# A change to a kernel

A Trainium2 kernel in raw Bass. Each change is traced through the code before it is run; then its result is given, and at the end why.

## The inputs

From the reference program:

~~~python
kernel_name = 'mk_gnn_preln_d4_gnn_r32_34ef06'
~~~

The reference program's inputs, by name, type and shape:

~~~text
x: float32 [3125, 256]
src: int32 [53125]
dst: int32 [53125]
edge_attr_4: float32 [53125, 4]
edge_attr_64: float32 [53125, 64]
L0_gnn_gamma: float32 [256]
L0_gnn_beta: float32 [256]
L0_gnn_W1: float32 [256, 256]
L0_gnn_a_src1: float32 [4, 64]
L0_gnn_a_dst1: float32 [4, 64]
L0_gnn_b1: float32 [256]
L0_gnn_W2: float32 [256, 256]
L0_gnn_a_src2: float32 [8, 32]
L0_gnn_a_dst2: float32 [8, 32]
L0_gnn_b2: float32 [256]
L0_gnn_Wu: float32 [512, 256]
L0_gnn_bu: float32 [256]
L1_gnn_mlp_w: float32 [5, 512, 256]
L1_gnn_mlp_b: float32 [5, 256]
L1_gnn_ew1: float32 [5, 1, 128]
L1_gnn_ew2: float32 [5, 3, 128]
L1_gnn_bn_g: float32 [5, 256]
L1_gnn_bn_b: float32 [5, 256]
L2_gnn_W: float32 [256, 256]
L2_gnn_b: float32 [256]
L3_gnn_W1: float32 [256, 576]
L3_gnn_b1: float32 [256]
L3_gnn_W2: float32 [256, 256]
L3_gnn_b2: float32 [256]
L3_gnn_W_ih: float32 [768, 256]
L3_gnn_b_ih: float32 [768]
L3_gnn_W_hh: float32 [768, 256]
L3_gnn_b_hh: float32 [768]
~~~

## The kernel

This version passes the check below. Parts that the changes do not touch are left out, as marked.

~~~python
from contextlib import ExitStack
import numpy as np
import concourse.bass as bass
from concourse import mybir
F32 = mybir.dt.float32
F16 = mybir.dt.float16
BF16 = mybir.dt.bfloat16
I32 = mybir.dt.int32
U32 = mybir.dt.uint32
ALU = mybir.AluOpType
ACT = mybir.ActivationFunctionType
AX = mybir.AxisListType
ET = mybir.EngineType
P = 128
N = 3125
NT = -(-N // P)
NP = NT * P
D = 256
# ... lines 19 to 24 left out
S = GR * NB
# ... lines 26 to 42 left out
HW = 16
HD = 512
# ... lines 45 to 48 left out
KD = NP * NP
ZF = 2000
PLAN_CHUNKS = 20
ED = 64
PADSRC, PADDST = NP - 1, 4095
TRASH = 1024
EJ = EP // P
ENDS = 2
RJ = 16
REC = ED + ENDS
BIG = 1.0e30
EPS = 1e-5
LAYERS = 5
W = 400
NC = NP // W
assert NC * W == NP and NC % 2 == 0
# ... lines 65 to 69 left out
assert EJ * P == EP and EJ % (2 * RJ) == 0 and EP - E <= P and SL % BLANK == 0 and PADSRC * NP + PADDST < KD + TRASH
# ... lines 71 to 92 left out
def looped(engine, rounds, work):
    work(0)
    with engine.Fori(1, rounds) as i:
# ... lines 96 to 98 left out
def read_registers(nc, table, at, count, engine, top):
    _, values = nc.values_load_multi_w_load_instructions(
        table[0:1, bass.ds(at, count)], engines=[engine], min_val=0, max_val=top,
        skip_runtime_bounds_check_because="the table is clamped to this range when it is made")
    return values
def program(nc, a, out):
    top = ExitStack()
    with top:
        def sb(name, shape, dt, ctx=top):
            return ctx.enter_context(nc.sbuf_tensor(name, shape, dt))
        def ps(name, shape, dt, ctx):
            return ctx.enter_context(nc.psum_tensor(name, shape, dt))
        def sem(name, over_stages=False):
            handle = nc.alloc_semaphore(name=name)
            (lasting if over_stages else of_stage).append(handle)
            return handle
# ... lines 115 to 123 left out
        top.enter_context(nc.allow_non_contiguous_dma(reason="small tables and columns, once"))
# ... lines 125 to 127 left out
        ident = sb("ident", [P, P], F32)
        ident16 = sb("ident16", [P, P], F16)
# ... lines 130 to 135 left out
        group_table = sb("group_table", [1, GROUPS], I32)
        by_src_table = sb("by_src_table", [1, SL], I32)
        by_src_first = sb("by_src_first", [P, SL], F32)
        edge_place = sb("edge_place", [P, EJ], I32)
        src_step = sb("src_step", [P, S], I32)
# ... lines 141 to 148 left out
        early = top.enter_context(ExitStack())
        zeros = sb("zeros", [P, ZF], F32, early)
        waits_passed = sem("waits_passed", True)
        blank = sb("blank", [P, BLANK, REC], I32, early)
# ... lines 153 to 158 left out
        place_pre = sb("place_pre", [P, PRE], I32, early)
        number_pre = sb("number_pre", [P, PRE], F32, early)
        src_raw = sb("src_raw", [KP, KB, P], I32, early)
        dst_raw = sb("dst_raw", [KP, KB, P], I32, early)
# ... lines 163 to 167 left out
        src_all = sb("src_all", [P, EJ], I32, early)
# ... lines 169 to 172 left out
        step_dram = dram("step_dram", [S], I32)
# ... lines 174 to 176 left out
        rec_dram = dram("rec_dram", [SL * P + P, REC], I32)
        att_dram = dram("att_dram", [NP, ROW], F32)
        count_dram = dram("count_dram", [KD + TRASH, 1], F32)
        by_src = dram("by_src", [NP, NP], F16)
        with ExitStack() as ctx:
            iota_i = sb("iota_i", [P, P], I32, ctx)
            pidx_i = sb("pidx_i", [P, 1], I32, ctx)
            dst_i = sb("dst_i", [HP, HJ], I32, ctx)
            lo_i = sb("lo_i", [HP, HJ], I32, ctx)
            hi_i = sb("hi_i", [HP, HJ], I32, ctx)
# ... lines 187 to 195 left out
            with nc.Block() as block:
                @block.sync
                def _(sp):
# ... lines 199 to 205 left out
                    with sp.Fori(0, NZ) as z:
# ... lines 207 to 217 left out
                def _(dve):
# ... lines 219 to 225 left out
                    o.did(nc.vector.tensor_scalar(ident[:], iota_row[:], pidx[:, 0:1], None, ALU.is_equal))
# ... lines 227 to 234 left out
                    with dve.Fori(0, HJ // HB) as b:
# ... lines 236 to 249 left out
                def _(pe):
                    pe.wait_ge(hist_zero, 1)
                    pe.nop().then_inc(hots_used, 2)
                    with pe.Fori(0, HJ // HB) as b:
# ... lines 254 to 260 left out
        def scatter_early(pool, first, last):
            for c in range(2 * first, 2 * last):
                if c % 2 == 0:
                    pool.wait_ge(placed, c * 16)
                    pool.nop().then_inc(waits_passed, 1)
# ... lines 266 to 268 left out
        def norm_vector(dve, name, source):
            order, var_ready, root_ready, scales_ready = (sem(name + x) for x in ("_order", "_var_ready", "_root_ready", "_scales_ready"))
# ... lines 271 to 273 left out
            with dve.Fori(0, NT // 5) as i:
# ... lines 275 to 289 left out
            dve.nop().then_inc(var_ready, 1)
            dve.wait_ge(root_ready, 1)
            o.link(nc.vector.reciprocal(rstd[:], root))
            o.link(nc.vector.scalar_tensor_tensor(shift[:], mean, -1.0, rstd[:], ALU.mult, ALU.mult))
            dve.nop().then_inc(scales_ready, 1)
            return var_ready, root_ready, scales_ready
        def norm_root(act, var_ready, root_ready, scales_ready):
            act.wait_ge(var_ready, 1)
            nc.scalar.activation(norm_small[:, 3, :], norm_small[:, 2, :], ACT.Sqrt).then_inc(root_ready, 1)
            act.wait_ge(scales_ready, 1)
# ... lines 300 to 308 left out
        def apply_tiles(source, target, ready):
            for t in range(NT):
                nc.scalar.activation(target[:, t, :], source[:, t, :], ACT.Relu, bias=shift[:, t:t + 1], scale=rstd[:, t:t + 1]).then_inc(ready, 1)
        with_acc = top.enter_context(ExitStack())
        acc = sb("acc", [P, NT, ROW], F32, with_acc)
        with_h0 = top.enter_context(ExitStack())
# ... lines 315 to 320 left out
        with ExitStack() as ctx:
            col = sb("col", [NT, 8], F32, ctx)
            col_i = sb("col_i", [NT, 4], I32, ctx)
# ... lines 324 to 329 left out
            step_i = sb("step_i", [GR, NB], I32, ctx)
# ... lines 331 to 335 left out
            chunk_i = sb("chunk_i", [GR, NB], I32, ctx)
            table_i = sb("table_i", [GR, NB], I32, ctx)
            srcrow = sb("srcrow", [GR, NB, P], I32, ctx)
            dstrow = sb("dstrow", [GR, NB, P], I32, ctx)
# ... lines 340 to 348 left out
            edge_i = sb("edge_i", [P, EJ], I32, ctx)
# ... lines 350 to 355 left out
            tile_i = sb("tile_i", [NT, 1], I32, ctx)
            steps_bc = sb("steps_bc", [NT, P], F32, ctx)
            iota_s = sb("iota_s", [NT, SL], I32, ctx)
# ... lines 359 to 367 left out
            turned = [ps(f"turned{i}", [P, 512], F32, ctx) for i in range(4)]
# ... lines 369 to 376 left out
            with nc.Block() as block:
# ... lines 378 to 395 left out
                def _(pe):
# ... lines 397 to 402 left out
                    nc.tensor.matmul(few[0:GR, 96:96 + NT], first_bc[:, 0:GR], ident[0:NT, 0:NT], start=True, stop=True).then_inc(pe_few, 1)
                    n = 0
                    pe.wait_ge(key_ready, 1)
                    for b in range(KB):
                        t = nc.tensor.transpose(turned[n % 4][:, b * KP:(b + 1) * KP], key_row[:, b, :], ident[0:KP, 0:KP])
# ... lines 408 to 417 left out
                    for what, rows in (("src", src_f), ("dl", dl_row), ("last", last_row)):
                        pe.wait_ge(row_ready, 1 + n)
                        for b in range(NB):
                            t = nc.tensor.transpose(turned[n % 4][:, b * GR:(b + 1) * GR], rows[:, b, :], ident[0:GR, 0:GR])
                        t.then_inc(turned_ready, 1)
                        n += 1
                    for c in range(4):
                        pe.wait_ge(turned_used, n - 3)
                        for b in range(NB):
                            t = nc.tensor.transpose(turned[n % 4][:, b * GR:(b + 1) * GR], attrrow[:, b, :, c], ident[0:GR, 0:GR])
# ... lines 428 to 451 left out
                def _(dve):
# ... lines 453 to 455 left out
                    o.link(nc.vector.scalar_tensor_tensor(key_row[:], src_raw[:], float(NP), dst_raw[:], ALU.mult, ALU.add))
# ... lines 457 to 506 left out
                    nc.vector.tensor_copy(key_raw[:], turned[0][:, 0:CH]).then_inc(turned_used, 1)
# ... lines 508 to 573 left out
                    for n, target in enumerate(targets, 1):
                        dve.wait_ge(turned_ready, n + 1)
                        nc.vector.tensor_copy(target, turned[n % 4][:, 0:S]).then_inc(turned_used, 1)
# ... lines 577 to 588 left out
        with ExitStack() as ctx:
# ... lines 590 to 603 left out
            with nc.Block() as block:
                @block.vector
                def _(dve):
                    o = Order(dve, w_order)
                    dve.wait_ge(w_in, 160)
                    for k in range(2):
                        for n in range(2):
# ... lines 611 to 613 left out
                            at = HD + n * HW
                            o.did(nc.vector.tensor_copy(wall[:, k, at:at + 8].rearrange("p (h o) -> p h o", o=2),
                                                        score_w[:, k, n, 0:4].unsqueeze(2).broadcast_to([P, 4, 2])))
                            o.link(nc.vector.tensor_copy(wall[:, k, at + 8:at + 16], score_w[:, k, n, 4:12]))
# ... lines 618 to 655 left out
            with nc.Block() as block:
# ... lines 657 to 667 left out
                def _(pe):
                    def turn(t):
# ... lines 670 to 672 left out
                        for k in range(2):
                            m = nc.tensor.transpose(p_zT[t % 2][:, k, :], zs[:, t % 2, k * P:(k + 1) * P], ident[:])
# ... lines 675 to 709 left out
        with_h0.close()
        end_stage()
        def rounds(engine, work):
            for k in range(4):
                work(k, k, 0)
            with engine.Fori(1, GROUPS // 4 - 1) as i:
# ... lines 716 to 721 left out
        with ExitStack() as ctx:
# ... lines 723 to 725 left out
            with ExitStack() as inner:
                idx = [sb(f"idx{r}", [P, U], I32, inner) for r in range(4)]
                rows = [sb(f"rows{r}", [P, U, ROW], F32, inner) for r in range(4)]
                number = [sb(f"number{r}", [P, 4], F32, inner) for r in range(4)]
                place = [sb(f"place{r}", [P, 2, 2], I32, inner) for r in range(4)]
# ... lines 731 to 764 left out
                with nc.Block() as block:
                    @block.sync
                    def _(sp):
                        def work(g, k, i):
                            q = k % 2
                            first, n = PARTS[k]
                            if not (isinstance(g, int) and g < 2):
                                sp.wait_ge(keys_used, g - 1)
                                sp.nop().then_inc(waits_passed, 1)
# ... lines 774 to 784 left out
                    def _(act):
                        def indices(g, r):
                            nc.scalar.copy(idx[r][:], src_step[:, bass.ds(g * U, U)]).then_inc(idx_ready, 1)
                        def take_scores(g, r, i):
# ... lines 789 to 791 left out
                            nc.scalar.copy(scores[:].rearrange("p (u h) -> p u h", u=U), slots(r)).then_inc(scores_ready, 1)
                        def edge_hot(g, r):
# ... lines 794 to 801 left out
                            nc.scalar.activation(hot[r][:], away[:], ACT.Relu, bias=1.0, scale=-1.0).then_inc(hot_ready, 1)
# ... lines 803 to 807 left out
                        def work(j, k, i):
# ... lines 809 to 817 left out
                            if isinstance(j, int) and j == 3:
                                act.wait_ge(blank_ready, 2)
                                act.dma_start(rec_dram[0:SL * P, :].rearrange("(p n r) c -> p n (r c)", p=P, r=BLANK),
                                              blank[:].rearrange("p r c -> p (r c)").unsqueeze(1).broadcast_to([P, SL // BLANK, BLANK * REC])
# ... lines 822 to 831 left out
                    def _(pool):
# ... lines 833 to 836 left out
                        def pair(r, n, before):
                            pool.wait_ge(placed, before * 16)
                            pool.nop().then_inc(waits_passed, 1)
# ... lines 840 to 843 left out
                        def work(j, k, i):
# ... lines 845 to 849 left out
                            if ahead:
# ... lines 851 to 853 left out
                                pool.nop().then_inc(waits_passed, 1)
# ... lines 855 to 874 left out
                    def _(pe):
                        def turn(g):
# ... lines 877 to 879 left out
                            pe.nop().then_inc(waits_passed, 1)
                            nc.tensor.transpose(p_in[:], scores[:], ident[:]).then_inc(turned_in, 1)
                        def turn_back(g):
# ... lines 883 to 885 left out
                            nc.tensor.matmul(p_run[:].rearrange("p u h -> p (u h)"), run[:], ident[0:U * HW, 0:U * HW],
# ... lines 887 to 933 left out
                        with pe.Fori(1, GROUPS // 4 - 1) as i:
# ... lines 935 to 937 left out
                    def _(dve):
# ... lines 939 to 1098 left out
                        with dve.Fori(1, GROUPS // 4 - 1) as i:
# ... lines 1100 to 1112 left out
            with ExitStack() as inner:
# ... lines 1114 to 1123 left out
                with nc.Block() as block:
                    @block.gpsimd
                    def _(pool):
                        counts = count_dram[0:KD, :].rearrange("(n f) o -> n (f o)", f=NP)
# ... lines 1128 to 1131 left out
                    def _(dve):
# ... lines 1133 to 1138 left out
                        with dve.Fori(0, R) as i:
# ... lines 1140 to 1159 left out
                        o.link(TT(x_sb[:], x_sb[:], brow[:, HD:].unsqueeze(1).broadcast_to([P, NT, D]), ALU.add))
                    @block.scalar
                    def _(act):
                        def round_of(i):
                            for u in range(5):
                                act.wait_ge(neg_ready, i * 5 + u + 1)
                                nc.scalar.activation(neg[:, u, :], neg[:, u, :], ACT.Exp).then_inc(exp_ready, 1)
                            for u in range(5):
                                act.wait_ge(val_turned, 5 + i * 5 + u + 1)
                                nc.scalar.copy(valT[:, u], p_val[u % 2][:]).then_inc(valT_ready, 1)
                        looped(act, R, round_of)
                    @block.tensor
                    def _(pe):
                        pe.nop().then_inc(val_turned, 5)
                        def round_of(i):
                            for u in range(5):
                                t = i * 5 + u
                                pe.wait_ge(elu_ready, t + 1)
                                if u >= 2 or not is_first(i):
                                    pe.wait_ge(valT_ready, t - 1)
                                for k in range(4):
                                    m = nc.tensor.transpose(p_val[u % 2][:, k, :], val[:, u, k * P:(k + 1) * P], ident[:])
                                m.then_inc(val_turned, 1)
                                pe.wait_ge(valT_ready, t + 1)
                                if u >= 2 or not is_first(i):
                                    pe.wait_ge(x_added, t - 1)
                                for k in range(4):
                                    m = nc.tensor.matmul(p_uni[u % 2][:], valT[:, u, k, :], wu[:, k, :], start=(k == 0), stop=(k == 3))
                                m.then_inc(uni_ready, 1)
                        looped(pe, R, round_of)
        with_acc.close()
        early.close()
# ... lines 1192 to 1218 stand in the diff
                def _(act):
                    apply_tiles(x_sb, h1, s_applied)
                @block.sync
                def _(sp):
# ... lines 1223 to 1232 stand in the diff
                        if t >= 2:
                            pe.wait_ge(s_taken, t - 1)
                        pe.wait_ge(s_applied, t + 1)
                        for m in range(2):
                            k = nc.tensor.transpose(p_turn[t % 2][:, m, :], h1[:, t, m * P:(m + 1) * P], ident[:])
                        k.then_inc(s_turned, 1)
                    for t in range(NT):
                        pe.wait_ge(s_taken, NT + t - 1 if t else NT)
# ... lines 1241 to 1259 stand in the diff
            chunk_in = [sem(f"l_chunk_in{q}") for q in range(2)]
            def load_chunk(sp, l, i, q):
                sp.wait_ge(chunk_used, l * NC + i * 2 + q + 1)
                sp.nop().then_inc(waits_passed, 1)
                sp.dma_start(cbuf[q][:], by_src.rearrange("(k p) n -> p k n", p=P)[:, :, bass.ds((i * 2 + q) * W, W)]).then_inc(chunk_in[q], 16)
            def aggregate(pe, l, c, q):
                pe.wait_ge(chunk_in[q], l * (16 * NC // 2) + (c - q) * 8 + 16)
                for m in range(2):
                    pe.wait_ge(agg_ready, l * (2 * NC) + c * 2 + m + 1)
                    for k in range(NT):
                        nc.tensor.matmul(p_lo[m][:], parts[:, k, m, 1, :], cbuf[q][:, k, :], start=(k == 0), stop=(k == NT - 1))
# ... lines 1271 to 1276 stand in the diff
                    act.wait_ge(agg_ready, l * (2 * NC) + c * 2 + m + 1)
                    nc.scalar.mul(low_sb[m][:], p_lo[m][:], 1.0 / LO).then_inc(low_out, 1)
# ... lines 1279 to 1300 stand in the diff
                @block.gpsimd
                def _(pool):
                    edges = a["edges"].rearrange("(p j) c -> p j c", p=P)
                    def load(b):
                        pool.dma_start(records[b % 3][:], edges[:, b * RJ:(b + 1) * RJ, :]).then_inc(records_in[b % 3], 16)
                    load(0)
                    for b in range(EJ // RJ):
                        if b >= 2:
                            pool.wait_ge(records_out[(b + 1) % 3], (b + 1) // 3 * (16 * RJ))
                        if b + 1 < EJ // RJ:
                            load(b + 1)
                        pool.wait_ge(records_in[b % 3], b // 3 * 16 + 16)
                        for j in range(RJ):
                            at = b * RJ + j
                            nc.gpsimd.indirect_dma_start(
                                rec_dram, bass.IndirectOffsetOnAxis(ap=edge_place[:, at:at + 1].bitcast(U32), axis=0),
                                records[b % 3][:, j, :], None).then_inc(records_out[b % 3], 16)
                    for q in range(3):
                        pool.wait_ge(records_out[q], len(range(q, EJ // RJ, 3)) * (16 * RJ))
# ... lines 1320 to 1341 stand in the diff
                                pe.wait_ge(chunk_in[0], l * (16 * NC // 2) + 16)
                                pe.wait_ge(agg_ready, l * (2 * NC) + 2)
                            if k >= 0:
                                pe.wait_ge(low_ready, l * NT + k + 1)
# ... lines 1346 to 1370 stand in the diff
                        for m in range(2):
                            r = nc.scalar.activation(hT[:, m, own], hT[:, m, own], ACT.Relu, bias=bn_rs[:, 2, m:m + 1],
# ... lines 1373 to 1380 stand in the diff
                            if t < NT:
                                act.wait_ge(turned, l * NT + t + 1)
                                nc.scalar.activation(parts[:, t, :, 0, :], p_turn[t % 2][:], ACT.Copy, scale=dinv[:, t:t + 1]).then_inc(high_ready, 1)
# ... lines 1384 to 1398 stand in the diff
                    for m in range(2):
                        nc.scalar.activation(hT[:, m, :], hT[:, m, :], ACT.Identity, bias=bn_rs[:, 2, m:m + 1], scale=bn_rs[:, 1, m:m + 1])
                @block.vector
# ... lines 1402 to 1408 stand in the diff
                    o.begin(4)
                    with dve.Fori(0, LAYERS) as l:
                        o.enter(l)
                        for t in range(NT):
                            dve.wait_ge(high_ready, l * NT + t + 1)
                            if t >= 2:
                                dve.wait_ge(low_ready, l * NT + t - 1)
                            STT(rest[t % 2][:], p_turn[t % 2][:], dinv[:, t:t + 1], parts[:, t, :, 0, :], ALU.mult, ALU.subtract).then_inc(rest_ready, 1)
                        with dve.Fori(0, NC) as c:
                            sum_up(dve, l, c)
                        for c in range(NC):
                            for m in range(2):
                                if c % 2 == 0:
                                    dve.wait_ge(new_ready, l * (2 * NC) + c * 2 + 2 + 4) if m == 0 else None
                                n = min(W, N - c * W)
                                k = nc.vector.bn_stats(bn_raw[:, m, c, :], hT[:, m, c * W:c * W + n])
                        o.link(k)
                        dve.nop().then_inc(waits_passed, 1)
                        for m in range(2):
                            k = nc.vector.bn_aggr(bn_mv[:, m, :], bn_raw[:, m].rearrange("p c s -> p (c s)"))
                        o.link(k)
                        o.link(TS(bn_rs[:, 3, :], bn_mv[:, :, 1], EPS, None, ALU.add))
                        dve.nop().then_inc(var_ready, 1)
                        dve.wait_ge(root_ready, l + 1)
                        gain, offset = (bn_tab[:, bass.ds(l, 1), n, :].rearrange("p o m -> p (o m)") for n in (1, 2))
                        nc.vector.reciprocal(bn_rs[:, 1, :], bn_rs[:, 0, :]).then_inc(halfway2, 1)
                        dve.wait_ge(halfway2, l * 3 + 1)
                        TT(bn_rs[:, 1, :], bn_rs[:, 1, :], gain, ALU.mult).then_inc(halfway2, 1)
                        dve.wait_ge(halfway2, l * 3 + 2)
                        TT(bn_rs[:, 2, :], bn_mv[:, :, 0], bn_rs[:, 1, :], ALU.mult).then_inc(halfway2, 1)
# ... lines 1439 to 1445 stand in the diff
                    for t in range(NT):
                        if t >= 2:
                            pe.wait_ge(s_taken, 2 * NT + t - 1)
                        for m in range(2):
                            k = nc.tensor.transpose(p_turn[t % 2][:, m, :], hT[:, m, t * P:(t + 1) * P], ident[:])
                        k.then_inc(s_turned, 1)
                @block.vector
                def _(dve):
                    for t in range(NT):
                        dve.wait_ge(s_turned, 2 * NT + t + 1)
                        nc.vector.tensor_tensor(x_sb[:, t, :].rearrange("p (m d) -> p m d", m=2), x_sb[:, t, :].rearrange("p (m d) -> p m d", m=2),
                                                p_turn[t % 2][:], ALU.add).then_inc(s_taken, 1)
        end_stage()
        with ExitStack() as ctx:
            hx = sb("hx", [P, NT, D], F32, ctx)
            hxT = sb("hxT", [P, 2, NP], F32, ctx)
            hw_parts = sb("hw_parts", [P, NT, 2, D], F16, ctx)
            low_sb = [sb(f"g_low{q}", [P, D], F32, ctx) for q in range(2)]
            sum_sb = [sb(f"g_sum{q}", [P, D], F32, ctx) for q in range(2)]
            rest = [sb(f"g_rest{q}", [P, D], F32, ctx) for q in range(2)]
            rows = [sb(f"g_rows{q}", [P, NP], F16, ctx) for q in range(2)]
            rowsT = [sb(f"g_rowsT{q}", [P, NT, P], F16, ctx) for q in range(2)]
            gw = sb("gw", [P, 2, D], F32, ctx)
            g_brow = sb("g_brow", [P, D], F32, ctx)
            row_copy = sb("row_copy", [P, NP], F16, ctx)
            inv_deg = [sb(f"inv_deg{q}", [P, 1], F32, ctx) for q in range(2)]
            has_deg = [sb(f"has_deg{q}", [P, 1], F32, ctx) for q in range(2)]
            p_turn = [ps(f"g_p_turn{v}", [P, 2, P], F32, ctx) for v in range(2)]
            p_prod = [ps(f"g_p_prod{v}", [P, D], F32, ctx) for v in range(2)]
            p_block = [ps(f"g_p_block{v}", [P, 5, P], F16, ctx) for v in range(2)]
            p_conv = [ps(f"g_p_conv{v}", [P, 2, D], F32, ctx) for v in range(2)]
            norm_scales("n3", x_sb)
            applied = sem("g_applied")
            (g_in, g_order, turned, taken, products, hw_ready, high_ready, rest_ready, low_ready, blocks, blocks_out, conv_ready, low_out,
             x_added, counted) = (sem("g_" + x) for x in (
                 "in", "order", "turned", "taken", "products", "hw_ready", "high_ready", "rest_ready", "low_ready", "blocks", "blocks_out",
                 "conv_ready", "low_out", "x_added", "counted"))
            rows_in = [sem(f"g_rows_in{q}") for q in range(2)]
            with nc.Block() as block:
# ... lines 1485 to 1489 left out
                def _(pe):
                    def turn(t):
# ... lines 1492 to 1494 left out
                        for m in range(2):
                            k = nc.tensor.transpose(p_turn[t % 2][:, m, :], hx[:, t, m * P:(m + 1) * P], ident[:])
                        k.then_inc(turned, 1)
# ... lines 1498 to 1509 left out
                def _(act):
                    apply_tiles(x_sb, hx, applied)
                    for t in range(NT + 1):
                        if t < NT:
                            act.wait_ge(hw_ready, t + 1)
                            nc.scalar.copy(hw_parts[:, t, 0, :], hx[:, t, :]).then_inc(high_ready, 1)
                        if t > 0:
                            act.wait_ge(rest_ready, t)
                            nc.scalar.mul(hw_parts[:, t - 1, 1, :], rest[(t - 1) % 2][:], LO).then_inc(low_ready, 1)
                @block.vector
                def _(dve):
                    def take(t):
                        dve.wait_ge(turned, t + 1)
                        nc.vector.tensor_copy(hxT[:, :, t * P:(t + 1) * P], p_turn[t % 2][:]).then_inc(taken, 1)
                    def leave_rest(t):
# ... lines 1525 to 1527 left out
                        nc.vector.tensor_tensor(rest[t % 2][:], hx[:, t, :], hw_parts[:, t, 0, :], ALU.subtract).then_inc(rest_ready, 1)
# ... lines 1529 to 1538 left out
            with nc.Block() as block:
                def source_tiles(engine, work):
                    with engine.Fori(0, NT // 2) as i:
# ... lines 1542 to 1544 left out
                def _(sp):
                    def load(t, q, i):
                        sp.wait_ge(blocks, t * 5 + 5)
                        sp.nop().then_inc(waits_passed, 1)
                        sp.wait_ge(counted, t + 1)
                        sp.nop().then_inc(waits_passed, 1)
# ... lines 1551 to 1583 left out
                def _(act):
# ... lines 1585 to 1589 left out
                    def low_sums(t, q, i):
                        act.wait_ge(conv_ready, t + 1)
                        act.wait_ge(x_added, t + 1)
                        nc.scalar.mul(low_sb[q][:], p_conv[q][:, 1, :], 1.0 / LO).then_inc(low_out, 1)
# ... lines 1594 to 1600 left out
                def _(dve):
# ... lines 1602 to 1608 left out
                    def finish(t, q):
# ... lines 1610 to 1614 left out
                        dve.wait_ge(low_out, t + 1)
                        o.link(nc.vector.tensor_tensor(sum_sb[q][:], p_conv[q][:, 0, :], low_sb[q][:], ALU.add))
# ... lines 1617 to 1628 left out
        with ExitStack() as ctx:
            GL = SL // 4
            h3 = sb("h3", [P, NT, D], F32, ctx)
            h3T = sb("h3T", [P, 2, NP], F32, ctx)
            m_in = sem("m_in")
            norm_scales("n4", x_sb)
            col_dram = dram("col_dram", [NP, D], F32)
            agg_sum = sb("agg_sum", [P, NT, D], F32, ctx)
            with ExitStack() as inner:
                row_part = sb("row_part", [P, NT, D], F32, inner)
                attr_w = sb("attr_w", [P, 2, D], F32, inner)
                with ExitStack() as inmost:
# ... lines 1641 to 1643 left out
                    p_turn = [ps(f"m_p_turn{v}", [P, 2, P], F32, inmost) for v in range(2)]
                    p_parts = [[ps(f"m_p_parts{v}{n}", [P, D], F32, inmost) for n in range(2)] for v in range(2)]
                    applied, turned, taken, products, row_ready, col_ready, col_out, w_zero = (
                        sem("m_" + x) for x in ("applied", "turned", "taken", "products", "row_ready", "col_ready", "col_out", "w_zero"))
                    with nc.Block() as block:
                        @block.sync
                        def _(sp):
# ... lines 1651 to 1655 left out
                            for part in range(5):
                                sp.wait_ge(col_ready, (part + 1) * 5)
                                sp.dma_start(col_dram.rearrange("(t p) d -> p t d", p=P)[:, part * 5:part * 5 + 5, :],
                                             col_part[:, part * 5:part * 5 + 5, :]).then_inc(col_out, 16)
# ... lines 1660 to 1665 left out
                        def _(pe):
                            def turn(t):
# ... lines 1668 to 1670 left out
                                for m in range(2):
                                    k = nc.tensor.transpose(p_turn[t % 2][:, m, :], h3[:, t, m * P:(m + 1) * P], ident[:])
                                k.then_inc(turned, 1)
# ... lines 1674 to 1688 left out
                        def _(act):
                            apply_tiles(x_sb, h3, applied)
                            for t in range(NT):
                                act.wait_ge(products, t + 1)
                                nc.scalar.copy(col_part[:, t, :], p_parts[t % 2][1][:]).then_inc(col_ready, 1)
                        @block.vector
                        def _(dve):
                            def take(t):
                                dve.wait_ge(turned, t + 1)
                                nc.vector.tensor_copy(h3T[:, :, t * P:(t + 1) * P], p_turn[t % 2][:]).then_inc(taken, 1)
# ... lines 1699 to 1706 left out
                ends = [sb(f"m_ends{q}", [P, 4, ENDS], I32, inner) for q in range(2)]
                idx = [sb(f"m_idx{q}", [P, 4], I32, inner) for q in range(2)]
# ... lines 1709 to 1726 left out
                with nc.Block() as block:
                    @block.sync
                    def _(sp):
                        def load(g, q, i):
# ... lines 1731 to 1733 left out
                            sp.nop().then_inc(waits_passed, 1)
# ... lines 1735 to 1742 left out
                    def _(pool):
                        def gather(g, q):
                            pool.wait_ge(idx_ready, g + 3)
                            pool.wait_ge(pre_added, g + 1)
                            pool.nop().then_inc(waits_passed, 1)
# ... lines 1748 to 1756 left out
                    def _(pe):
                        pe.nop().then_inc(attrT_ps, 2)
                        def turn(g, q, i):
                            pe.wait_ge(attrs_in[q], i * 16 + 16)
                            pe.wait_ge(turned_sb, g)
                            for v in range(2):
                                r = nc.tensor.transpose(p_attrT[:, v, :], attrs[q][:, 2 * v:2 * v + 2, :].rearrange("p u c -> p (u c)"), ident[:])
# ... lines 1764 to 1803 left out
                    def _(act):
                        act.nop().then_inc(idx_ready, 2)
                        def prepare(g, q, i):
# ... lines 1807 to 1809 left out
                            nc.scalar.copy(idx[q][:], ends[q][:, :, 0:1].rearrange("p u o -> p (u o)")).then_inc(idx_ready, 1)
# ... lines 1811 to 1813 left out
                            nc.scalar.copy(attrT[q][:], p_attrT[:])
                            act.wait_ge(hotT_ps, g + 1)
                            nc.scalar.copy(hotT[q][:], p_hotT[:]).then_inc(turned_sb, 1)
                        def finish(g, q):
                            act.wait_ge(pre_added, g + 3)
                            nc.scalar.activation(msg[q][:], msg[q][:], ACT.Relu).then_inc(msg_ready, 1)
# ... lines 1820 to 1894 left out
            aggT = [sb(f"u_aggT{q}", [P, 2, P], F32, ctx) for q in range(2)]
# ... lines 1896 to 1904 left out
            (u_in, u_order, bias_ready, agg_ready, turns, copies, second, agg2_ready, slot_ready, gates_ps, rz_ready, rz_done, tanh_in,
             tanh_done, rows_ready) = (sem("u_" + x) for x in (
                 "in", "order", "bias_ready", "agg_ready", "turns", "copies", "second", "agg2_ready", "slot_ready", "gates_ps", "rz_ready",
# ... lines 1908 to 1916 left out
            with nc.Block() as block:
# ... lines 1918 to 1925 left out
                def _(pool):
                    def store(t, q, i):
                        pool.wait_ge(rows_ready, t + 1)
                        pool.nop().then_inc(waits_passed, 1)
                        pool.dma_start(out[bass.ds(t * P, P), :], x_sb[:, bass.ds(t, 1), :].rearrange("p o d -> p (o d)")).then_inc(stored, 16)
                    with pool.Fori(0, NT - 1) as t:
# ... lines 1932 to 1936 left out
                def _(pe):
                    pe.wait_ge(u_in, 96)
                    def turn(g, q, n, source):
                        for m in range(2):
                            r = nc.tensor.transpose(p_t[n][:, m, :], source[q][:, m * P:(m + 1) * P], ident[:])
                        r.then_inc(turns, 1)
                    def output_product(q):
                        for k in range(2):
                            r = nc.tensor.matmul(p_2[q][:], aggT[q][:, k, :], w2[:, k, :], start=(k == 0), stop=(k == 1))
                        r.then_inc(second, 1)
                    pe.wait_ge(agg_ready, 1)
# ... lines 1948 to 1952 left out
                    def work(t, q, i):
                        ahead = not (isinstance(t, int) and t == NT - 1)
                        if ahead:
                            pe.wait_ge(agg_ready, t + 2)
# ... lines 1957 to 1980 left out
                def _(act):
                    act.nop().then_inc(gates_ps, 1)
                    def take_first(t, q):
                        nc.scalar.copy(hslot[q][:], h3T[:, :, bass.ds(t * P, P)]).then_inc(slot_ready, 1)
                        act.wait_ge(turns, t * 2 + 1)
                        nc.scalar.copy(aggT[q][:], p_t[0][:]).then_inc(copies, 1)
                    def take_second(t, q):
                        act.wait_ge(turns, t * 2 + 2)
                        nc.scalar.copy(agg2T[q][:], p_t[1][:]).then_inc(copies, 1)
# ... lines 1990 to 2004 left out
                def _(dve):
# ... lines 2006 to 2011 left out
                    def copy_sums(t, q):
                        nc.vector.tensor_copy(agg[q][:], agg_sum[:, bass.ds(t, 1), :].rearrange("p o d -> p (o d)")).then_inc(agg_ready, 1)
# ... lines 2014 to 2042 left out
NAMES = {
# ... lines 2044 to 2046 left out
    "mlp_w": "L1_gnn_mlp_w", "mlp_b": "L1_gnn_mlp_b", "ew1": "L1_gnn_ew1", "ew2": "L1_gnn_ew2", "bn_g": "L1_gnn_bn_g", "bn_b": "L1_gnn_bn_b",
# ... lines 2048 to 2051 left out
def kernel(**inputs):
# ... lines 2053 to 2059 left out
    arrays = {
        "x": padded(given["x"], NP),
# ... lines 2062 to 2076 left out
~~~

## The check

Each version is built for the chip and then run in the instruction-level simulator with its race detector on. The run must end, and the outputs must be finite and agree with the reference within bounds. A version can fail by a data race, a semaphore race, a deadlock, NaN or inf, wrong values, a read of memory that it has not written, or a refusal by the build. The simulator fills memory that was never written with NaN and refuses most reads of bytes that still belong to an earlier tile.

## Change 1, to the kernel above

~~~diff
--- before.py
+++ after.py
@@ -1192,27 +1192,24 @@
         end_stage()
         with ExitStack() as ctx:
             hT = sb("hT", [P, 2, NP], F32, ctx)
-            aggT = sb("aggT", [P, 2, NP], F32, ctx)
-            parts = sb("parts", [P, NT, 2, 2, P], F16, ctx)
-            cbuf = [sb(f"cbuf{q}", [P, NT, W], F16, ctx) for q in range(2)]
-            wslot = sb("wslot", [P, 4, D], F32, ctx)
+            wtop = sb("wtop", [P, 2, D], F32, ctx)
+            wbot = sb("wbot", [P, 2, D], F32, ctx)
+            ewT_now = sb("ewT_now", [P, 2, 4], F32, ctx)
+            ewT = sb("ewT", [P, LAYERS, 2, 4], F32, ctx)
             ewslot = sb("ewslot", [4, D], F32, ctx)
             FT = sb("FT", [4, NP], F32, ctx)
             dinv_rep = sb("dinv_rep", [P, NP], F32, ctx)
-            records = [sb(f"records{q}", [P, RJ, REC], I32, ctx) for q in range(3)]
-            low_sb = [sb(f"low_sb{m}", [P, W], F32, ctx) for m in range(2)]
-            rest = [sb(f"rest{v}", [P, 2, P], F32, ctx) for v in range(2)]
             bn_tab = sb("bn_tab", [P, LAYERS, 3, 2], F32, ctx)
-            bn_raw = sb("bn_raw", [P, 2, NC, 6], F32, ctx)
-            bn_mv = sb("bn_mv", [P, 2, 2], F32, ctx)
             bn_rs = sb("bn_rs", [P, 4, 2], F32, ctx)
             dinv_dram = dram("dinv_dram", [NP], F32)
             p_hi = [ps(f"p_hi{m}", [P, W], F32, ctx) for m in range(2)]
             p_lo = [ps(f"p_lo{m}", [P, W], F32, ctx) for m in range(2)]
             p_new = [ps(f"p_new{m}", [P, W], F32, ctx) for m in range(2)]
             p_turn = [ps(f"l_p_turn{v}", [P, 2, P], F32, ctx) for v in range(2)]
-            h1 = aggT[:].rearrange("p m n -> p (m n)").rearrange("p (t d) -> p t d", d=D)
+            with_h1 = ctx.enter_context(ExitStack())
+            h1 = sb("h1", [P, NT, D], F32, with_h1)
             norm_scales("n2", x_sb)
+            ew_zero = sem("s_ew_zero")
             s_turned, s_taken, s_in, s_applied = sem("s_turned"), sem("s_taken"), sem("s_in"), sem("s_applied")
             with nc.Block() as block:
                 @block.scalar
@@ -1223,10 +1220,16 @@
                     sp.dma_start(dinv_dram.rearrange("(t p) -> p t", p=P), dinv[:]).then_inc(s_in, 16)
                     sp.wait_ge(s_in, 16)
                     sp.dma_start(dinv_rep[:], dinv_dram.partition_broadcast(P)).then_inc(s_in, 16)
+                    sp.dma_start(wbot[:], a["mlp_w"][0, D:].rearrange("(k p) d -> p k d", p=P)).then_inc(s_in, 16)
+                    sp.dma_start(wtop[:], a["mlp_w"][0, 0:D].rearrange("(k p) d -> p k d", p=P)).then_inc(s_in, 16)
+                    sp.wait_ge(ew_zero, 1)
+                    sp.dma_start(ewT[:, :, 0, 3:4], a["ew1"].rearrange("l c d -> d l c")).then_inc(s_in, 16)
+                    for c in range(3):
+                        sp.dma_start(ewT[:, :, 1, c:c + 1], a["ew2"][:, c:c + 1].rearrange("l c d -> d l c")).then_inc(s_in, 16)
                     for n, name in enumerate(("mlp_b", "bn_g", "bn_b")):
                         for m in range(2):
                             sp.dma_start(bn_tab[:, :, n, m], a[name].rearrange("l (m p) -> m p l", m=2)[m]).then_inc(s_in, 16)
-                    sp.wait_ge(s_in, 16 * 8)
+                    sp.wait_ge(s_in, 16 * 14)
                 @block.tensor
                 def _(pe):
                     for t in range(NT):
@@ -1241,19 +1244,28 @@
                         nc.tensor.transpose(p_turn[t % 2][0:4, 0, :], F_sb[:, t, :], ident[:]).then_inc(s_turned, 1)
                 @block.vector
                 def _(dve):
+                    nc.vector.memset(ewT[:], 0.0).then_inc(ew_zero, 1)
                     nc.vector.memset(bn_rs[:, 1, :], 1.0)
                     nc.vector.memset(bn_rs[:, 2, :], 0.0)
-                    nc.vector.memset(ewslot[:], 0.0)
                     for t in range(NT):
                         dve.wait_ge(s_turned, t + 1)
                         nc.vector.tensor_copy(hT[:, :, t * P:(t + 1) * P], p_turn[t % 2][:]).then_inc(s_taken, 1)
                     for t in range(NT):
                         dve.wait_ge(s_turned, NT + t + 1)
                         nc.vector.tensor_copy(FT[:, t * P:(t + 1) * P], p_turn[t % 2][0:4, 0, :]).then_inc(s_taken, 1)
+            with_h1.close()
+            parts = sb("parts", [P, NT, 2, 2, P], F16, ctx)
+            cbuf = [sb(f"cbuf{q}", [P, NT, W], F16, ctx) for q in range(2)]
+            records = [sb(f"records{q}", [P, RJ, REC], I32, ctx) for q in range(3)]
+            low_sb = [sb(f"low_sb{m}", [P, W], F32, ctx) for m in range(2)]
+            rest = [sb(f"rest{v}", [P, 2, P], F32, ctx) for v in range(2)]
+            bn_raw = sb("bn_raw", [P, 2, NC, 6], F32, ctx)
+            bn_mv = sb("bn_mv", [P, 2, 2], F32, ctx)
+            node_sum = [sb(f"node_sum{m}", [P, W], F32, ctx) for m in range(2)]
             (turned, rest_ready, high_ready, low_ready, sums, low_out, agg_ready, news, new_ready, chunk_used, scales_ready,
-             var_ready, root_ready, bn_order, scaled, w_loaded, w_used) = (sem("l_" + x) for x in (
+             var_ready, root_ready, bn_order, scaled, w_loaded, new_taken, ew_turned, ew_ready, ewT_ready, top_loaded) = (sem("l_" + x) for x in (
                  "turned", "rest_ready", "high_ready", "low_ready", "sums", "low_out", "agg_ready", "news", "new_ready", "chunk_used",
-                 "scales_ready", "var_ready", "root_ready", "bn_order", "scaled", "w_loaded", "w_used"))
+                 "scales_ready", "var_ready", "root_ready", "bn_order", "scaled", "w_loaded", "new_taken", "ew_turned", "ew_ready", "ewT_ready", "top_loaded"))
             halfway, halfway2 = sem("l_halfway"), sem("l_halfway2")
             records_in = [sem(f"l_records_in{q}") for q in range(3)]
             records_out = [sem(f"l_records_out{q}") for q in range(3)]
@@ -1271,6 +1283,14 @@
                         nc.tensor.matmul(p_hi[m][:], parts[:, k, m, 0, :], cbuf[q][:, k, :], start=(k == 0), stop=False)
                     nc.tensor.matmul(p_hi[m][:], ewslot[:, m * P:(m + 1) * P], FT[:, bass.ds(c * W, W)],
                                      start=False, stop=True).then_inc(sums, 1)
+                    if m == 0:
+                        state_product(pe, l, c)
+            def state_product(pe, l, c):
+                for m in range(2):
+                    pe.wait_ge(new_taken, l * (2 * NC) + c * 2 + m + 1)
+                    for k in range(2):
+                        r = nc.tensor.matmul(p_new[m][:], wtop[:, k, m * P:(m + 1) * P], hT[:, k, bass.ds(c * W, W)], start=(k == 0), stop=(k == 1))
+                    r.then_inc(news, 1)
             def take_low(act, l, c):
                 for m in range(2):
                     act.wait_ge(sums, l * (2 * NC) + c * 2 + m + 1)
@@ -1279,22 +1299,27 @@
                 act.nop().then_inc(chunk_used, 1)
             def sum_up(dve, l, c):
                 for m in range(2):
-                    dve.wait_ge(low_out, l * (2 * NC) + c * 2 + m + 1)
-                    part = aggT[:, m, bass.ds(c * W, W)]
-                    nc.vector.tensor_tensor(part, p_hi[m][:], low_sb[m][:], ALU.add).then_inc(halfway, 1)
-                    dve.wait_ge(halfway, l * (2 * NC) + c * 2 + m + 1)
-                    nc.vector.tensor_tensor(part, part, dinv_rep[:, bass.ds(c * W, W)], ALU.mult).then_inc(agg_ready, 1)
+                    at = l * (2 * NC) + c * 2 + m
+                    dve.wait_ge(low_out, at + 1)
+                    dve.wait_ge(new_ready, at + 1)
+                    nc.vector.tensor_tensor(node_sum[m][:], p_hi[m][:], low_sb[m][:], ALU.add).then_inc(agg_ready, 1)
+                    dve.wait_ge(agg_ready, at + 3)
+                    nc.vector.tensor_tensor(node_sum[m][:], node_sum[m][:], dinv_rep[:, bass.ds(c * W, W)], ALU.mult).then_inc(halfway, 1)
+                    dve.wait_ge(halfway, at + 1)
+                    dve.wait_ge(news, at + 1)
+                    nc.vector.tensor_tensor(node_sum[m][:], node_sum[m][:], p_new[m][:], ALU.add).then_inc(new_taken, 1)
             with nc.Block() as block:
                 @block.sync
                 def _(sp):
-                    with sp.Fori(0, LAYERS) as l:
+                    for l in range(LAYERS):
                         for q in range(2):
                             load_chunk(sp, l, 0, q)
-                        sp.wait_ge(w_used, l + 1)
-                        sp.nop().then_inc(waits_passed, 1)
-                        sp.dma_start(wslot[:], a["mlp_w"][bass.ds(l, 1)].rearrange("l (k p) d -> p (l k) d", p=P)).then_inc(w_loaded, 16)
-                        sp.dma_start(ewslot[0:3, P:D], a["ew2"][bass.ds(l, 1)].rearrange("l c d -> (l c) d")).then_inc(w_loaded, 16)
-                        sp.dma_start(ewslot[3:4, 0:P], a["ew1"][bass.ds(l, 1)].rearrange("l c d -> (l c) d")).then_inc(w_loaded, 16)
+                        if l > 0:
+                            sp.wait_ge(news, l * (2 * NC))
+                            sp.dma_start(wtop[:], a["mlp_w"][l, 0:D].rearrange("(k p) d -> p k d", p=P)).then_inc(top_loaded, 16)
+                        if l + 1 < LAYERS:
+                            sp.wait_ge(turned, (l + 1) * NT)
+                            sp.dma_start(wbot[:], a["mlp_w"][l + 1, D:].rearrange("(k p) d -> p k d", p=P)).then_inc(w_loaded, 16)
                         with sp.Fori(1, NC // 2) as i:
                             for q in range(2):
                                 load_chunk(sp, l, i, q)
@@ -1320,22 +1345,22 @@
                 @block.tensor
                 def _(pe):
                     pe.nop().then_inc(chunk_used, 2)
-                    def layer_product(l, c):
-                        pe.wait_ge(agg_ready, l * (2 * NC) + c * 2 + 4)
-                        for m in range(2):
-                            pe.wait_ge(new_ready, l * (2 * NC) + c * 2 + m + 1)
-                            for k in range(4):
-                                state = (hT if k < 2 else aggT)[:, k % 2, bass.ds(c * W, W)]
-                                r = nc.tensor.matmul(p_new[m][:], wslot[:, k, m * P:(m + 1) * P], state, start=(k == 0), stop=(k == 3))
-                            r.then_inc(news, 1)
                     with pe.Fori(0, LAYERS) as l:
+                        pe.wait_ge(w_loaded, l * 16)
+                        pe.wait_ge(ewT_ready, l + 1)
+                        pe.wait_ge(new_taken, l * (2 * NC) + 1)
+                        for k in range(2):
+                            r = nc.tensor.matmul(p_new[0][0:4, 0:D], ewT_now[:, k, :], wbot[:, k, :],
+                                                 start=(k == 0), stop=(k == 1))
+                        r.then_inc(ew_turned, 1)
                         for t in range(NT + LAG):
                             if t < NT:
                                 if t % PT == 0:
                                     pe.wait_ge(scaled, l * (NT // PT) + t // PT + 1)
                                 pe.wait_ge(rest_ready, l * NT + t + 1)
-                                for m in range(2):
-                                    r = nc.tensor.transpose(p_turn[t % 2][:, m, :], hT[:, m, t * P:(t + 1) * P], ident[:])
+                                for k in range(2):
+                                    r = nc.tensor.matmul(p_turn[t % 2][:].rearrange("p m d -> p (m d)"), hT[:, k, t * P:(t + 1) * P], wbot[:, k, :],
+                                                         start=(k == 0), stop=(k == 1))
                                 r.then_inc(turned, 1)
                             k = t - LAG
                             if k == 0:
@@ -1346,25 +1371,23 @@
                                 for m in range(2):
                                     nc.tensor.matmul(p_lo[m][:], parts[:, k, m, 1, :], cbuf[0][:, k, :], start=(k == 0), stop=(k == NT - 1))
                                     nc.tensor.matmul(p_hi[m][:], parts[:, k, m, 0, :], cbuf[0][:, k, :], start=(k == 0), stop=False)
-                        pe.wait_ge(w_loaded, l * 48 + 48)
+                        pe.wait_ge(ew_ready, l + 1)
                         for m in range(2):
                             nc.tensor.matmul(p_hi[m][:], ewslot[:, m * P:(m + 1) * P], FT[:, 0:W], start=False, stop=True).then_inc(sums, 1)
+                        pe.wait_ge(top_loaded, l * 16)
+                        state_product(pe, l, 0)
                         with pe.Fori(0, NC // 2 - 1) as i:
                             for q in (1, 0):
-                                c = i * 2 + (1 if q else 2)
-                                aggregate(pe, l, c, q)
-                                layer_product(l, c - 1)
+                                aggregate(pe, l, i * 2 + (1 if q else 2), q)
                         aggregate(pe, l, NC - 1, 1)
-                        layer_product(l, NC - 2)
-                        layer_product(l, NC - 1)
                 @block.scalar
                 def _(act):
                     act.nop().then_inc(new_ready, 2)
                     def take_new(l, c):
-                        act.wait_ge(news, l * (2 * NC) + c * 2 + 2)
-                        act.nop().then_inc(waits_passed, 1)
                         for m in range(2):
-                            nc.scalar.activation(hT[:, m, bass.ds(c * W, W)], p_new[m][:], ACT.Relu,
+                            act.wait_ge(new_taken, l * (2 * NC) + c * 2 + m + 3)
+                            act.nop().then_inc(waits_passed, 1)
+                            nc.scalar.activation(hT[:, m, bass.ds(c * W, W)], node_sum[m][:], ACT.Relu,
                                                  bias=bn_tab[:, bass.ds(l, 1), 0, m]).then_inc(new_ready, 1)
                     def norm_piece(piece):
                         own = slice(piece * PT * P, (piece + 1) * PT * P)
@@ -1373,8 +1396,11 @@
                                                      scale=bn_rs[:, 1, m:m + 1])
                         r.then_inc(scaled, 1)
                     with act.Fori(0, LAYERS) as l:
+                        nc.scalar.copy(ewT_now[:], ewT[:, bass.ds(l, 1)].rearrange("p o k c -> p (o k) c")).then_inc(ewT_ready, 1)
                         act.wait_ge(scales_ready, l + 1)
                         norm_piece(0)
+                        act.wait_ge(ew_turned, l + 1)
+                        nc.scalar.copy(ewslot[:], p_new[0][0:4, 0:D]).then_inc(ew_ready, 1)
                         for t in range(NT + 1):
                             if t % PT == 0 and t // PT + 1 < NT // PT:
                                 norm_piece(t // PT + 1)
@@ -1384,15 +1410,9 @@
                             if t > 0:
                                 act.wait_ge(rest_ready, l * NT + t + 2)
                                 nc.scalar.mul(parts[:, t - 1, :, 1, :], rest[(t - 1) % 2][:], LO).then_inc(low_ready, 1)
-                        take_low(act, l, 0)
-                        with act.Fori(0, NC // 2 - 1) as i:
-                            for q in (1, 0):
-                                c = i * 2 + (1 if q else 2)
-                                take_low(act, l, c)
-                                take_new(l, c - 1)
-                        take_low(act, l, NC - 1)
-                        take_new(l, NC - 2)
-                        take_new(l, NC - 1)
+                        with act.Fori(0, NC) as c:
+                            take_low(act, l, c)
+                            take_new(l, c)
                         act.wait_ge(var_ready, l + 1)
                         nc.scalar.activation(bn_rs[:, 0, :], bn_rs[:, 3, :], ACT.Sqrt).then_inc(root_ready, 1)
                     act.wait_ge(scales_ready, LAYERS + 1)
@@ -1402,7 +1422,7 @@
                 def _(dve):
                     TT, TS, STT = nc.vector.tensor_tensor, nc.vector.tensor_scalar, nc.vector.scalar_tensor_tensor
                     dve.nop().then_inc(rest_ready, 2)
-                    dve.nop().then_inc(w_used, 1)
+                    dve.nop().then_inc(new_taken, 2)
                     dve.nop().then_inc(scales_ready, 1)
                     dve.nop().then_inc(agg_ready, 2)
                     o = Order(dve, bn_order)
@@ -1439,7 +1459,6 @@
                         dve.wait_ge(halfway2, l * 3 + 3)
                         o.link(TT(bn_rs[:, 2, :], offset, bn_rs[:, 2, :], ALU.subtract))
                         dve.nop().then_inc(scales_ready, 1)
-                        dve.nop().then_inc(w_used, 1)
             with nc.Block() as block:
                 @block.tensor
                 def _(pe):
~~~

### Trace

1. Hunks in order.
 - Setup: `aggT`, `wslot` go. `wtop`, `wbot`, `ewT`, `ewT_now` come. `h1` gets its own stack `with_h1`, and `ew_zero` is new.
 - Sync stage: five more DMAs, with `s_in` waited to 16 * 14.
 - Vector stage: memset of `ewT` instead of `ewslot`. `parts`, `cbuf`, `records` and others are allocated after `with_h1.close()`, and `node_sum` is new.
 - Semaphores: `w_used` goes. `new_taken`, `ew_turned`, `ew_ready`, `ewT_ready`, `top_loaded` come.
 - `aggregate` calls `state_product` after m == 0.
 - `sum_up` works in `node_sum` and adds `p_new`.
 - Sync loop is unrolled and reloads `wtop` and `wbot`.
 - PE multiplies by `wbot` in place of transposing, makes `ewslot` through `p_new[0]`, and runs `state_product(pe, l, 0)` after both chunk-0 sums.
 - ACT copies `ewT_now` and `ewslot`, and runs `take_low`, `take_new` per chunk, reading `node_sum`.
 - Vector: opening increment of `new_taken` by 2, last `w_used` removed.

2. Space. `aggT` is 2 * 3200 * 4 = 25600 bytes and `wslot` 4096. `wtop` plus `wbot` are 4096, `ewT` 160, `ewT_now` 32, `node_sum` 3200. During the loop the total falls. `h1` (25 * 256 * 4 = 25600) is freed before `parts` (25600) and `cbuf` (40000) are taken, and their first writes are in the next `nc.Block()`. No space fault.

3. Setup DMAs: two for dinv, two for weights, one `ew1`, three `ew2`, six tables, so 14. That agrees with `16 * 14`. The `ewT` DMAs follow `sp.wait_ge(ew_zero, 1)`, which the memset increments. Shapes: `ewT[:, :, 0, 3:4]` is [128, 5, 1], and `"l c d -> d l c"` gives the same. The old layout put ew2 in rows 0:3 of columns P:D and ew1 in row 3 of columns 0:P. The new k = 1, c = 0..2 and k = 0, c = 3 match. All of `ewT` is written.

4. Algebra. `p_turn` viewed as [128, 256] receives hT_t.T @ wbot, nodes on partitions, 1024 bytes, inside one bank. `parts` then holds dinv times that in high and low halves. `ewslot` is ewT_now.T @ wbot, [4, 256]. The product by the bottom weights is linear, so applying `dinv_rep` afterwards and adding the top product gives the same result as before. Operands are legal: SBUF inputs, fp32 PSUM output, and each DVE add has one PSUM input.

5. `p_new[0]` used for `ewslot`. PE waits `new_taken` at l * 2NC + 1. With the opening 2, that value is reached by the m = 0 add of the last chunk of layer l - 1, which is its last reader. ACT copies after `ew_turned`, and `state_product(pe, l, 0)` follows `pe.wait_ge(ew_ready, l + 1)`. ACT reaches that copy after `norm_piece(0)`, and of ACT's signals PE waits only for `ewT_ready` first. No cycle and no overlap.

6. Weight reloads. `wbot` for l + 1 waits `turned` at (l + 1) * NT, after every layer-l read. PE waits `w_loaded` at l * 16. `wtop` waits `news` at l * 2NC, with NC = 8: at l = 1 it is 16, all of layer 0's products. PE waits `top_loaded` at l * 16. One DMA of each is in flight. SP has loaded chunks 0 and 1 before these waits, so PE can reach `turned`. This closes.

7. `node_sum` and the middle counts, layer 0, c = 3. at = 6 + m. DVE waits `new_ready` at 7 for m = 0; opening 2 plus four activations of chunks 0 and 1 plus m = 0 of chunk 2 give 7, so the former reader is done. `agg_ready` at + 3 = 9 is its own increment (2 + 7). `halfway` 7 is its own. `news` 7 is m = 0 of chunk 3. ACT waits `new_taken` 6 + 0 + 3 = 9 = 2 + 7. These are exact. The last chunk c = 7 ends at `new_ready` 18, and bn_stats for c = 6 waits 12 + 6 = 18. Closed.

8. Does ACT overwrite hT while PE reads it? `take_new` m = 0 writes `hT[:, 0, chunk]`. `state_product` reads both halves k = 0, 1 of the same chunk for each m, so its m = 1 product also reads `hT[:, 0, chunk]`. For c >= 1, `aggregate` runs `state_product` after m == 0 and before the m = 1 sums. ACT's `take_low` for m = 1 waits `sums` c * 2 + 2, which comes later in PE order than both products. PE matmuls complete in program order (the Trainium skill, the TensorE page), so chunks 1 to 7 are ordered.

9. Chunk 0 differs. PE issues both `sums` increments, then `pe.wait_ge(top_loaded, l * 16)`, then `state_product(pe, l, 0)`. At l = 0, `take_low` m = 0 and m = 1 can pass with `sums` 1 and 2, before any state product. PE's m = 0 product raises `news` to 1. DVE m = 0 waits `news` 1, adds, and raises `new_taken` to 3. ACT waits `new_taken` 0 + 0 + 0 + 3 = 3, then writes `hT[:, 0, 0:400]`.
 PE's m = 1 product waits `new_taken` 2, already met by the opening nop. Its k = 0 matmul reads `hT[:, 0, 0:400]` and signals only through `news` 2, on the k = 1 matmul. Does any wait on the ACT path need `news` 2? DVE needs it only for its m = 1 add, which is after the `new_taken` increment to 3. `low_out`, `agg_ready` and `new_ready` lead to nothing later on PE than the sums. So the read and the ACT write are unordered, in every layer.

10. Is the gap closed by timing? The m = 1 read starts just after m = 0 ends, while ACT must follow a DVE add; the overwrite is usually later. That is no ordering: engines synchronise only through semaphores (the Trainium skill, the architecture page). A detector working from orderings sees it.

11. Other accesses. PE's next-layer products wait `scaled`, which follows all ACT writes. `ewslot` is rewritten after `scales_ready`, which is downstream of the last sums. `chunk_used` comes after both sums. `p_hi` reuse waits `agg_ready`. These hold, and no deadlock was found.

12. Forecast: the build and counts hold, and values would usually be right. The first fault is the unordered pair on `hT[:, 0, 0:400]`: PE's m = 1, k = 0 read in `state_product(pe, l, 0)` against ACT's m = 0 activation in `take_new(l, 0)`. That is a data race, in layer 0 already.

Verdict before the run: it fails with a data race (chance of passing: 14 in 100).

### Result

The version failed with a data race.

~~~text
RaceCondition: Single-core race (core 0)
WRITE(hT) without proper synchronization with prior op READ(hT) which is PE instruction #3359, but this WRITE is only synchronized with PE instructions through #3358.
Prior Instruction I-7290 :  PE Matmult wait:S[l_new_taken]>=R[PE_tmp_7037] out=[dt.float32@p_new1_set:[[400, 128], [1, 400]]] in=[dt.float32@hT_set:[[6400, 128], [1, 400]], dt.float32@wtop_set+128:[[512, 128], [1, 128]]] start_tensor_calc=True stop_tensor_calc=False tile_size=(128, 128) tile_position=(0, 0) 
Current Instruction I-7926 : ACT Activation out=[dt.float32@hT_set:R[Activation_tmp_7924][[6400, 128], [1, 400]]] in=[dt.float32@node_sum0_set:[[400, 128], [1, 400]], dt.float32@bn_tab_set:R[Activation_tmp_7918][[30, 128], [6, 1]], 1, 0] func=ActivationFunctionType.Relu  update:S[l_new_ready]++1
~~~

## Trying a fix

Step 9 found this fault. PE #3359 reads `hT` into `p_new1`, the m = 1, k = 0 matmul; `I-7926` is the ACT write, ordered only through #3358, the m = 0 product. Before its first write ACT must wait for both of the chunk's `news` increments, as it did before the change.

~~~diff
--- before.py
+++ after.py
@@ -1385,4 +1385,6 @@
                     act.nop().then_inc(new_ready, 2)
                     def take_new(l, c):
+                        act.wait_ge(news, l * (2 * NC) + c * 2 + 2)
+                        act.nop().then_inc(waits_passed, 1)
                         for m in range(2):
                             act.wait_ge(new_taken, l * (2 * NC) + c * 2 + m + 3)
~~~

The wait at l * 16 + c * 2 + 2 puts both products' reads before either `hT` write of that chunk. PE's m = 1 product needs only the previous chunk's `new_taken`, or the opening 2, never this ACT write, so no cycle arises. `news` starts at zero and rises only on PE, in order. No space is added. The remaining risk is a second fault that the race hid, in left-out lines or in the later layers. Chance of passing: 87 in 100.

The patched version passed the check.

The message places the fault in chunk 0, since its `hT` read has a fixed address with no offset. The patch adds the wait to every chunk, where for chunks 1 to 7 `sums` already orders the reads, so the pass alone does not single out chunk 0. It does show that no other fault the check sees lay behind it; the patched version was not run on a chip. The patch cures the fault. It gives up the overlap of ACT's m = 0 write with PE's m = 1 product in chunk 0. "ACT must wait" is too strong: state products issued before chunk 0's m = 1 `sums` would also order it.

## Why change 1 failed

The deciding rule is the architecture page's: engines run in parallel and only semaphores order them. One wait covers both products because the second increment sits on the last matmul, and the TensorE page has matmuls complete in program order. Before the change, the wait for both `news` increments in `take_new` protected `hT`. A chip is exposed too, since nothing there holds ACT back; an early write would feed new state into the m = 1 product. How often is not run.

The trace in hindsight. The forecast was right, by the true cause. Step 9 decided it, and step 8 rightly holds chunks 1 to 7 ordered by `sums`. Recounted, the 14 DMAs of step 3 and the counts 7, 9, 7, 7, 9 and 18 of step 7 hold. One count is false: step 1 says "five more DMAs", but the diff adds six (`wbot`, `wtop`, one from `ew1`, three from `ew2`), which takes the old 8 to 14. The slip does not touch the verdict. Step 10's "the overwrite is usually later" is a guess that no run shows. The patched version passed with one added wait and its nop, so steps 5 to 7 and 11 hid no other fault the check sees.

To carry over. When a computation that reads a buffer in two passes is moved and the consumer's single wait for both passes is split per half, check that the in-place overwrite of one half is ordered, by its own wait or through another, after every pass that reads that half, and trace the peeled first chunk apart from the loop, since its issue order can differ.
